# A change to a kernel

A Trainium2 kernel in raw Bass. Each change is traced through the code before it is run; then its result is given, and at the end why.

## The inputs

From the reference program:

~~~python
kernel_name = 'mk_adj_resnorm_d2_adj_512_52d435'
~~~

The reference program's inputs, by name, type and shape:

~~~text
x: float32 [128, 128, 512]
adj: int32 [128, 128, 128]
L0_gnn_W1: float32 [512, 1024]
L0_gnn_att_src1: float32 [4, 256]
L0_gnn_att_dst1: float32 [4, 256]
L0_gnn_b1: float32 [1024]
L0_gnn_W2: float32 [1024, 512]
L0_gnn_att_src2: float32 [1, 512]
L0_gnn_att_dst2: float32 [1, 512]
L0_gnn_b2: float32 [512]
L1_gnn_W: float32 [512, 512]
L1_gnn_a: float32 [1024, 1]
~~~

## The kernel

This version passes the check below.

~~~python
from contextlib import ExitStack
import concourse.bass as bass
from concourse import mybir
F32 = mybir.dt.float32
F32R = mybir.dt.float32r
BF16 = mybir.dt.bfloat16
I32 = mybir.dt.int32
ALU = mybir.AluOpType
ACT = mybir.ActivationFunctionType
AX = mybir.AxisListType
P = 128
MASKED = -9e15
SLOPE = 0.2
EPS = 1e-5
def resnorm_gat_kernel(nc, x, x_t, adj_t, w1, a_src1, a_dst1, b1, w2, a_src2, a_dst2, b2, w3, a3, out):
    B, N, D = x.shape
    H, F = a_src1.shape
    HF = H * F
    assert N == P and D % P == 0 and F == 256 and D == 512
    KT1, KT2, KT3 = D // P, HF // P, D // P
    C1 = HF + 2 * H
    C1P = C1 // 3
    C2 = D + 4
    C2P = C2 // 2
    S1 = HF - 2 * C1P
    S2 = D - C2P
    LOOP_FROM, LOOP_TO, STEPS = 6, B - 4, B + 4
    with ExitStack() as ctx:
        def sb(name, shape, dt=F32):
            return ctx.enter_context(nc.sbuf_tensor(name, shape, dt))
        def sem(name):
            return ctx.enter_context(nc.semaphore(name))
        ident = sb("ident", [P, P])
        not_eye = sb("not_eye", [P, P], BF16)
        minus_one = sb("minus_one", [P, 1])
        w1_hi, w1_lo = sb("w1_hi", [P, KT1, C1], F32R), sb("w1_lo", [P, KT1, C1], F32R)
        w2_hi, w2_lo = sb("w2_hi", [P, KT2, C2], F32R), sb("w2_lo", [P, KT2, C2], F32R)
        w3_hi, w3_lo = sb("w3_hi", [P, KT3, C2], F32R), sb("w3_lo", [P, KT3, C2], F32R)
        b1_rows = sb("b1_rows", [P, C1])
        b2_rows = sb("b2_rows", [P, D])
        w_raw = sb("w_raw", [P, 3, HF])
        wa1, wa2, wa3 = sb("wa1", [P, KT1, 2 * H]), sb("wa2", [P, KT2, 4]), sb("wa3", [P, KT3, 4])
        xt = sb("xt", [P, 2, D])
        xt_hi, xt_lo = sb("xt_hi", [P, 2, D], F32R), sb("xt_lo", [P, 2, D], F32R)
        x_in, x_b2 = sb("x_in", [P, 2, D]), sb("x_b2", [P, 2, D])
        adj = sb("adj", [P, 2, N], I32)
        mask0, mask1 = sb("mask0", [P, 2, N], BF16), sb("mask1", [P, 2, N], BF16)
        mask_t = sb("mask_t", [P, N], BF16)
        att1, att2, att3 = sb("att1", [P, 2 * H]), sb("att2", [P, 2]), sb("att3", [P, 2])
        xl = sb("xl", [P, C1])
        xl_hi, xl_lo = sb("xl_hi", [P, HF], F32R), sb("xl_lo", [P, HF], F32R)
        z1, e1, p1 = sb("z1", [P, H * N]), sb("e1", [P, H * N]), sb("p1", [P, H, N])
        p1_split = sb("p1_split", [P, H, 2, N], F32R)
        nmax1 = sb("nmax1", [P, H])
        den1, rden1 = sb("den1", [P, H]), sb("rden1", [P, H])
        p1_n = sb("p1_n", [P, H, N])
        o_hi = sb("o_hi", [P, HF // P, N])
        o1, ex, h = sb("o1", [P, HF]), sb("ex", [P, HF]), sb("h", [P, HF])
        ht_hi, ht_lo = sb("ht_hi", [P, HF], F32R), sb("ht_lo", [P, HF], F32R)
        x2 = sb("x2", [P, C2])
        x2_hi, x2_lo = sb("x2_hi", [P, C2], F32R), sb("x2_lo", [P, C2], F32R)
        z2, e2, p2 = sb("z2", [P, N]), sb("e2", [P, N]), sb("p2", [P, N])
        p2_hi, p2_lo = sb("p2_hi", [P, N], F32R), sb("p2_lo", [P, N], F32R)
        nmax2 = sb("nmax2", [P, 1])
        den2, rden2 = sb("den2", [P, 1]), sb("rden2", [P, 1])
        y2, x1 = sb("y2", [P, D]), sb("x1", [P, 2, D])
        x1_hi, x1_lo = sb("x1_hi", [P, D], F32R), sb("x1_lo", [P, D], F32R)
        wh = sb("wh", [P, C2])
        wh_hi, wh_lo = sb("wh_hi", [P, C2], F32R), sb("wh_lo", [P, C2], F32R)
        z3, e3, p3 = sb("z3", [P, N]), sb("e3", [P, N]), sb("p3", [P, N])
        p3_hi, p3_lo = sb("p3_hi", [P, N], F32R), sb("p3_lo", [P, N], F32R)
        nmax3 = sb("nmax3", [P, 1])
        den3, rden3 = sb("den3", [P, 1]), sb("rden3", [P, 1])
        relu3, x1_relu3, y3 = sb("relu3", [P, D]), sb("x1_relu3", [P, D]), sb("y3", [P, D])
        res = sb("res", [P, 2, D])
        ln2, ln3 = sb("ln2", [P, 16]), sb("ln3", [P, 16])
        wide = ctx.enter_context(nc.psum_tensor("wide", [P, 3, 512], F32))
        pair = ctx.enter_context(nc.psum_tensor("pair", [P, 2, 512], F32))
        heads = ctx.enter_context(nc.psum_tensor("heads", [P, 2, 512], F32))
        score = ctx.enter_context(nc.psum_tensor("score", [P, 512], F32))
        heads_parts = heads[:, :, :].rearrange("p b (t a n) -> p (b t) a n", a=2, n=N)
        vectors1_in, vectors2_in, vectors3_in, bias_in = map(
            sem, ("vectors1_in", "vectors2_in", "vectors3_in", "bias_in"))
        raw_in = [sem(f"raw_in_{u}") for u in range(KT1 + KT2 // 2 + KT3 // 2)]
        xt_in, x_in_s, adj_in, res_out = (
            [sem(f"{n}_{c}") for c in range(2)] for n in ("xt_in", "x_in_s", "adj_in", "res_out"))
        ident_zero, ident_made, consts_made = sem("ident_zero"), sem("ident_made"), sem("consts_made")
        pads_made, w_hi_made, w_lo_made, product_made = map(sem, ("pads_made", "w_hi_made", "w_lo_made", "product_made"))
        wa_hi_made, wa_lo_made = sem("wa_hi_made"), sem("wa_lo_made")
        (xt_hi_s, xt_lo_s, x_b2_s, mask_t_s, mask0_s, mask1_s) = map(
            sem, ("xt_hi_s", "xt_lo_s", "x_b2_s", "mask_t_s", "mask0_s", "mask1_s"))
        (xw1_s, bcast1_s, pt1_s, av1_s) = map(sem, ("xw1_s", "bcast1_s", "pt1_s", "av1_s"))
        (hw2_s, bcast2_s, pt2_s, av2_s, x1t_s) = map(sem, ("hw2_s", "bcast2_s", "pt2_s", "av2_s", "x1t_s"))
        (xw3_s, bcast3_s, av3_s) = map(sem, ("xw3_s", "bcast3_s", "av3_s"))
        (att1_s, xl_s, xl_hi_s, xl_lo_s) = map(sem, ("att1_s", "xl_s", "xl_hi_s", "xl_lo_s"))
        (nmax1_s, z1_s, e1_s, p1_s, rden1_s, p1_hi_s, p1_lo_s) = map(
            sem, ("nmax1_s", "z1_s", "e1_s", "p1_s", "rden1_s", "p1_hi_s", "p1_lo_s"))
        (p1_n_s, o_hi_s, o1_s, ex_s, h_s, ht_hi_s, ht_lo_s) = map(sem, ("p1_n_s", "o_hi_s", "o1_s", "ex_s", "h_s", "ht_hi_s", "ht_lo_s"))
        x2_s, wh_s = sem("x2_s"), sem("wh_s")
        (att2_s, x2_hi_s, x2_lo_s, nmax2_s, z2_s, e2_s, p2_s, rden2_s, p2_hi_s, p2_lo_s) = map(
            sem, ("att2_s", "x2_hi_s", "x2_lo_s", "nmax2_s", "z2_s", "e2_s", "p2_s",
                  "rden2_s", "p2_hi_s", "p2_lo_s"))
        (y2_s, bn2_s, mv2_s, ve2_s, lnv2_s, guess2_s, step2_s, factor2_s, rstd2_s, x1_s, x1_hi_s, x1_lo_s) = map(
            sem, ("y2_s", "bn2_s", "mv2_s", "ve2_s", "lnv2_s", "guess2_s", "step2_s", "factor2_s", "rstd2_s",
                  "x1_s", "x1_hi_s", "x1_lo_s"))
        (att3_s, wh_hi_s, wh_lo_s, nmax3_s, z3_s, e3_s, p3_s, rden3_s, p3_hi_s, p3_lo_s) = map(
            sem, ("att3_s", "wh_hi_s", "wh_lo_s", "nmax3_s", "z3_s", "e3_s", "p3_s",
                  "rden3_s", "p3_hi_s", "p3_lo_s"))
        (relu3_s, x1_relu3_s, y3_s, bn3_s, mv3_s, ve3_s, lnv3_s, guess3_s, step3_s, factor3_s, rstd3_s, res_s) = map(
            sem, ("relu3_s", "x1_relu3_s", "y3_s", "bn3_s", "mv3_s", "ve3_s", "lnv3_s", "guess3_s", "step3_s",
                  "factor3_s", "rstd3_s", "res_s"))
        def live(g):
            return not isinstance(g, int) or 0 <= g < B
        def is_step(i, n):
            return isinstance(i, int) and i == n
        def wait(eng, s, g, per=1, short=0):
            if not isinstance(g, int) or g >= 0:
                eng.wait_ge(s, g * per + (per - short))
        def wait_dma(eng, s, g, c):
            if not isinstance(g, int) or g >= 0:
                eng.wait_ge(s[c], 8 * g + (16 - 8 * c))
        def run(eng, step):
            for i in range(LOOP_FROM):
                step(i, i % 2)
            with eng.Fori(LOOP_FROM, LOOP_TO, 2) as i:
                step(i, 0)
                step(i + 1, 1)
            for i in range(LOOP_TO, STEPS):
                step(i, i % 2)
        a1_rows = (h, o1)
        a2_rows, a3_rows = res, x1
        scratch = (y3, relu3, x1_relu3)
        vectors1 = [(r[:, k * F:(k + 1) * F], k * F, F) for r in a1_rows for k in range(H)]
        vectors2 = [(a2_rows[:, j, :], 0, D) for j in range(2)]
        vectors3 = [(a3_rows[:, j, :], 0, D) for j in range(2)]
        W1, W2, W3 = ((1, HF, w1_hi, w1_lo, wa1, vectors1), (2, D, w2_hi, w2_lo, wa2, vectors2),
                      (3, D, w3_hi, w3_lo, wa3, vectors3))
        slots = [w_raw[:, 0], w_raw[:, 1], w_raw[:, 2], xl[:, 0:HF]] + [w_raw[:, u % 3] for u in range(6)]
        parts = []
        for w, src, kts, per in ((W1, w1, KT1, 1), (W2, w2, KT2, 2), (W3, w3, KT3, 2)):
            for kt in range(0, kts, per):
                u = len(parts)
                done = parts[-1][6] + parts[-1][2] * len(parts[-1][0][5]) if parts else 0
                parts.append((w, kt, per, src, slots[u].rearrange("p (t n) -> p t n", t=per),
                              u - (4 if u < 7 else 3), done))
        PARTS1, PARTS2, PARTS3 = range(4), range(4, 8), range(8, 10)
        def products_through(u):
            return parts[u][6] + parts[u][2] * len(parts[u][0][5])
        def wait_weight(eng, us):
            eng.wait_ge(w_hi_made, us[-1] + 1)
            eng.wait_ge(w_lo_made, us[-1] + 1)
            eng.wait_ge(wa_hi_made, parts[us[0]][0][0])
            eng.wait_ge(wa_lo_made, parts[us[0]][0][0])
        block = ctx.enter_context(nc.Block())
        @block.sync
        def _(sp):
            def rows(v, n):
                return v.unsqueeze(0).broadcast_to([P, n])
            def load_part(u):
                _w, kt, n, src, raw, before, _ = parts[u]
                if before >= 0:
                    sp.wait_ge(w_hi_made, before + 1)
                    sp.wait_ge(w_lo_made, before + 1)
                    sp.wait_ge(product_made, products_through(before))
                sp.dma_start(raw, src[kt * P:(kt + n) * P, :].rearrange("(t p) n -> p t n", p=P)).then_inc(raw_in[u], 16)
            def load_xt(g, c):
                if live(g):
                    wait(sp, xt_hi_s, g - 2)
                    wait(sp, xt_lo_s, g - 2)
                    sp.dma_start(xt[:, c, :], x_t[g]).then_inc(xt_in[c], 16)
            def load_x(g, c):
                if live(g):
                    wait(sp, x_b2_s, g - 2)
                    sp.dma_start(x_in[:, c, :], x[g]).then_inc(x_in_s[c], 16)
            def load_adj(g, c):
                if live(g):
                    wait(sp, mask_t_s, g - 2)
                    wait(sp, mask1_s, g - 2)
                    sp.dma_start(adj[:, c, :], adj_t[g]).then_inc(adj_in[c], 16)
            def step(i, c):
                load_x(i, c)
                load_xt(i + 2, c)
                load_adj(i + 1, 1 - c)
                if is_step(i, 0):
                    load_part(PARTS3[1])
                g = i - 4
                if live(g):
                    wait(sp, res_s, g)
                    sp.dma_start(out[g], res[:, c, :]).then_inc(res_out[c], 16)
            load_xt(0, 0)
            load_part(0)
            sp.dma_start(a1_rows[0][:, :], rows(a_src1.rearrange("h f -> (h f)"), HF)).then_inc(vectors1_in, 16)
            sp.dma_start(a1_rows[1][:, :], rows(a_dst1.rearrange("h f -> (h f)"), HF)).then_inc(vectors1_in, 16)
            for u in PARTS1[1:]:
                load_part(u)
            sp.dma_start(a2_rows[:, 0, :], rows(a_src2.rearrange("h f -> (h f)"), D)).then_inc(vectors2_in, 16)
            sp.dma_start(a2_rows[:, 1, :], rows(a_dst2.rearrange("h f -> (h f)"), D)).then_inc(vectors2_in, 16)
            sp.dma_start(b1_rows[:, 0:HF], rows(b1, HF)).then_inc(bias_in, 16)
            sp.dma_start(b2_rows[:, :], rows(b2, D)).then_inc(bias_in, 16)
            load_adj(0, 0)
            load_xt(1, 1)
            sp.dma_start(a3_rows[:, :, :].rearrange("p a b -> p (a b)"),
                         rows(a3.rearrange("f o -> (f o)"), 2 * D)).then_inc(vectors3_in, 16)
            for u in (*PARTS2, PARTS3[0]):
                load_part(u)
            run(sp, step)
            for c in range(2):
                sp.wait_ge(res_out[c], 16 * (B // 2))
        @block.tensor
        def _(pe):
            pe.wait_ge(consts_made, 1)
            def split_matmul(dst, k, kts, lhs, rhs, products=(0, 1, 2)):
                for n in products:
                    a, b = ((0, 0), (0, 1), (1, 0))[n]
                    for ch, d in enumerate(dst):
                        mm = pe.matmul(d, lhs[a], rhs[b](ch), start=(k == 0 and n == 0),
                                       stop=(k == kts - 1 and n == 2), skip_group_check=True)
                return mm
            def xw1(g, c, kts, products=(0, 1, 2)):
                if not live(g):
                    return
                if kts[0] == 0 and products[0] == 0:
                    if isinstance(g, int) and g == 0:
                        wait_weight(pe, PARTS1)
                    wait(pe, xt_hi_s, g)
                    wait(pe, xt_lo_s, g)
                    wait(pe, wh_s, g - 3)
                    wait(pe, p2_lo_s, g - 2)
                for k in kts:
                    mm = split_matmul(
                        [wide[:, ch, 0:C1P] for ch in range(3)], k, KT1,
                        (xt_hi[:, c, k * P:(k + 1) * P], xt_lo[:, c, k * P:(k + 1) * P]),
                        (lambda ch: w1_hi[:, k, ch * C1P:(ch + 1) * C1P],
                         lambda ch: w1_lo[:, k, ch * C1P:(ch + 1) * C1P]), products)
                if kts[-1] == KT1 - 1:
                    mm.then_inc(xw1_s, 1)
            def hw2(g, kts):
                if not live(g):
                    return
                if kts[0] == 0:
                    if isinstance(g, int) and g == 0:
                        wait_weight(pe, PARTS2)
                    wait(pe, y2_s, g - 1)
                    wait(pe, z3_s, g - 2)
                for k in kts:
                    if k in (0, KT2 // 2):
                        half = 1 if k == 0 else 0
                        wait(pe, ht_hi_s, g, 2, half)
                        wait(pe, ht_lo_s, g, 2, half)
                    mm = split_matmul(
                        [pair[:, ch, 0:C2P] for ch in range(2)], k, KT2,
                        (ht_hi[:, k * P:(k + 1) * P], ht_lo[:, k * P:(k + 1) * P]),
                        (lambda ch: w2_hi[:, k, ch * C2P:(ch + 1) * C2P],
                         lambda ch: w2_lo[:, k, ch * C2P:(ch + 1) * C2P]))
                if kts[-1] == KT2 - 1:
                    mm.then_inc(hw2_s, 1)
            def xw3(g, kts):
                if not live(g):
                    return
                if kts[0] == 0:
                    if isinstance(g, int) and g == 0:
                        wait_weight(pe, PARTS3)
                    wait(pe, x1_hi_s, g)
                    wait(pe, x1_lo_s, g)
                    if not isinstance(g, int) or g + 2 < B:
                        wait(pe, xl_s, g + 2)
                for k in kts:
                    mm = split_matmul(
                        [wide[:, ch, 0:C2P] for ch in range(2)], k, KT3,
                        (x1_hi[:, k * P:(k + 1) * P], x1_lo[:, k * P:(k + 1) * P]),
                        (lambda ch: w3_hi[:, k, ch * C2P:(ch + 1) * C2P],
                         lambda ch: w3_lo[:, k, ch * C2P:(ch + 1) * C2P]))
                if kts[-1] == KT3 - 1:
                    mm.then_inc(xw3_s, 1)
            def spread(dst, col, n, done):
                for k in range(n):
                    mm = pe.matmul(dst[:, k * N:(k + 1) * N], col[:, k:k + 1].broadcast_to([P, P]), ident[:, :],
                                   is_transpose=True, start=(k == 0), stop=(k == n - 1), skip_group_check=True)
                mm.then_inc(done, 1)
            def bcast1(g):
                if live(g):
                    wait(pe, att1_s, g)
                    wait(pe, p1_lo_s, g - 1)
                    spread(score, att1, H, bcast1_s)
            def bcast2(g):
                if live(g):
                    wait(pe, att2_s, g)
                    wait(pe, x1_lo_s, g - 1)
                    spread(wide[:, 2, :], att2, 1, bcast2_s)
            def bcast3(g):
                if live(g):
                    wait(pe, att3_s, g)
                    if not isinstance(g, int) or g + 1 < B:
                        wait(pe, x2_s, g + 1)
                    spread(pair[:, 1, :], att3, 1, bcast3_s)
            def pt1(g):
                if live(g):
                    wait(pe, p1_n_s, g)
                    for k in range(H):
                        mm = pe.transpose(score[:, k * N:(k + 1) * N], p1_n[:, k, :], ident[:, :])
                    mm.then_inc(pt1_s, 1)
            def pt2(g):
                if live(g):
                    wait(pe, p2_s, g)
                    pe.transpose(wide[:, 2, 0:N], p2[:, :], ident[:, :]).then_inc(pt2_s, 1)
            def av1(g, half):
                if live(g):
                    if half == 0:
                        wait(pe, p1_hi_s, g)
                        wait(pe, p1_lo_s, g)
                        wait(pe, xl_hi_s, g)
                        wait(pe, xl_lo_s, g)
                        wait(pe, y3_s, g - 3)
                    else:
                        wait(pe, o1_s, g, 2, 1)
                    for t in range(4):
                        f = half * 4 + t
                        for n, v in enumerate((xl_hi, xl_lo)):
                            mm = pe.matmul(heads[:, t // 2, (t % 2) * 2 * N:(t % 2 + 1) * 2 * N],
                                           v[:, f * P:(f + 1) * P],
                                           p1_split[:, f * P // F].rearrange("p a b -> p (a b)"),
                                           start=(t % 2 == 0 and n == 0), stop=(t % 2 == 1 and n == 1),
                                           skip_group_check=True)
                    mm.then_inc(av1_s, 1)
            def av_wide(dst, p_hi, p_lo, v_hi, v_lo, done):
                for n, (a, b) in enumerate(((p_hi, v_hi), (p_hi, v_lo), (p_lo, v_hi))):
                    mm = pe.matmul(dst, a[:, :], b[:, 0:D], start=(n == 0), stop=(n == 2))
                mm.then_inc(done, 1)
            def av2(g):
                if live(g):
                    wait(pe, p2_hi_s, g)
                    wait(pe, p2_lo_s, g)
                    wait(pe, x2_hi_s, g)
                    wait(pe, x2_lo_s, g)
                    av_wide(pair[:, 0, :], p2_hi, p2_lo, x2_hi, x2_lo, av2_s)
            def x1t(g, c):
                if live(g):
                    wait(pe, x1_s, g)
                    if not isinstance(g, int) or g + 2 < B:
                        wait(pe, xl_s, g + 2)
                    for k in range(KT3):
                        mm = pe.transpose(wide[:, 2, k * P:(k + 1) * P], x1[:, c, k * P:(k + 1) * P],
                                          ident[:, :])
                    mm.then_inc(x1t_s, 1)
            def av3(g):
                if live(g):
                    wait(pe, p3_hi_s, g)
                    wait(pe, p3_lo_s, g)
                    wait(pe, wh_hi_s, g)
                    wait(pe, wh_lo_s, g)
                    if not isinstance(g, int) or g + 2 < B:
                        wait(pe, o1_s, g + 2, 2)
                    av_wide(heads[:, 0, :], p3_hi, p3_lo, wh_hi, wh_lo, av3_s)
            def step(i, c):
                xw1(i, c, [0], (0, 1))
                av1(i - 1, 1)
                xw1(i, c, [0], (2,))
                xw1(i, c, [1, 2, 3])
                hw2(i - 1, [0])
                bcast1(i)
                hw2(i - 1, [1, 2, 3])
                av3(i - 3)
                hw2(i - 1, [4, 5])
                x1t(i - 2, c)
                hw2(i - 1, [6, 7])
                xw3(i - 2, [0])
                bcast2(i - 1)
                xw3(i - 2, [1])
                pt1(i)
                xw3(i - 2, [2, 3])
                pt2(i - 1)
                av1(i, 0)
                bcast3(i - 2)
                av2(i - 1)
            run(pe, step)
        @block.scalar
        def _(act):
            act.preload_act_table_set("natural_log_exp_and_others")
            def weight_hi(us):
                for u in us:
                    (_, cols, hi, *_), kt, n, _src, raw, _before, _done = parts[u]
                    act.wait_ge(raw_in[u], 16)
                    act.activation(hi[:, kt:kt + n, 0:cols], raw, ACT.Copy).then_inc(w_hi_made, 1)
            def attention_hi(us):
                _, cols, hi, _lo, wa, _vectors = parts[us[0]][0]
                act.wait_ge(product_made, products_through(us[-1]))
                act.wait_ge(pads_made, 3)
                act.activation(hi[:, :, cols:], wa[:, :, :], ACT.Copy).then_inc(wa_hi_made, 1)
            def wh_copy(g):
                if live(g):
                    wait(act, att3_s, g)
                    wait(act, wh_lo_s, g - 1)
                    wait(act, wh_hi_s, g - 1)
                    act.activation(wh[:, :].rearrange("p (a b) -> p a b", a=2), wide[:, 0:2, 0:C2P],
                                   ACT.Copy).then_inc(wh_s, 1)
            def wh_halves(g):
                if live(g):
                    wait(act, wh_s, g)
                    wait(act, av3_s, g - 1)
                    act.activation(wh_hi[:, :], wh[:, :], ACT.Copy).then_inc(wh_hi_s, 1)
            def exp3(g):
                if live(g):
                    wait(act, e3_s, g)
                    wait(act, nmax3_s, g)
                    wait(act, p3_lo_s, g - 1)
                    wait(act, rden3_s, g - 1)
                    act.activation(p3[:, :], e3[:, :], ACT.Exp, bias=nmax3[:, 0:1],
                                   accum_out=den3[:, 0:1]).then_inc(p3_s, 1)
                    wait(act, rden3_s, g)
                    wait(act, av3_s, g - 1)
                    act.activation(p3_hi[:, :], p3[:, :], ACT.Copy, scale=rden3[:, 0:1]).then_inc(p3_hi_s, 1)
            def x1_halves(g):
                if live(g):
                    wait(act, x1t_s, g)
                    wait(act, xw3_s, g - 1)
                    act.activation(x1_hi[:, :], wide[:, 2, :], ACT.Copy).then_inc(x1_hi_s, 1)
            def ht_halves(g, half):
                if live(g):
                    cols = slice(half * 512, (half + 1) * 512)
                    wait(act, h_s, g, 2, 1 - half)
                    wait(act, hw2_s, g - 1)
                    act.activation(ht_hi[:, cols], h[:, cols], ACT.Copy, bias=-1.0).then_inc(ht_hi_s, 1)
            def xt_halves(g, c):
                if live(g):
                    wait_dma(act, xt_in, g, c)
                    wait(act, xw1_s, g - 2)
                    act.activation(xt_hi[:, c, :], xt[:, c, :], ACT.Copy).then_inc(xt_hi_s, 1)
            def root_guess(g, ln, ve_s, rstd_s, lnv_s, guess_s):
                if live(g):
                    wait(act, ve_s, g)
                    wait(act, rstd_s, g - 1)
                    act.activation(ln[:, 9:10], ln[:, 8:9], ACT.Ln).then_inc(lnv_s, 1)
                    wait(act, lnv_s, g)
                    act.activation(ln[:, 10:11], ln[:, 9:10], ACT.Exp, scale=-0.5).then_inc(guess_s, 1)
            def relu_part3(g):
                if live(g):
                    wait(act, av3_s, g)
                    wait(act, x1_relu3_s, g - 1)
                    act.activation(relu3[:, :], heads[:, 0, :], ACT.Relu, scale=1.0 - SLOPE).then_inc(relu3_s, 1)
            def xl_halves(g):
                if live(g):
                    wait(act, xl_s, g)
                    wait(act, av1_s, g - 1, 2)
                    act.activation(xl_hi[:, :], xl[:, 0:HF], ACT.Copy).then_inc(xl_hi_s, 1)
            def exp1(g):
                if live(g):
                    wait(act, e1_s, g)
                    wait(act, nmax1_s, g)
                    wait(act, p1_n_s, g - 1)
                    wait(act, rden1_s, g - 1)
                    for k in range(H):
                        act.activation(p1[:, k, :], e1[:, k * N:(k + 1) * N], ACT.Exp, bias=nmax1[:, k:k + 1],
                                       accum_out=den1[:, k:k + 1]).then_inc(p1_s, 1)
            def p1_halves(g):
                if live(g):
                    wait(act, pt1_s, g)
                    wait(act, av1_s, g - 1, 2)
                    act.activation(p1_split[:, :, 0, :], score[:, :].rearrange("p (k s) -> p k s", k=H),
                                   ACT.Copy).then_inc(p1_hi_s, 1)
            def x2_copy(g):
                if live(g):
                    wait(act, att2_s, g)
                    wait(act, x2_lo_s, g - 1)
                    wait(act, x2_hi_s, g - 1)
                    act.activation(x2[:, :].rearrange("p (a b) -> p a b", a=2), pair[:, :, 0:C2P],
                                   ACT.Copy).then_inc(x2_s, 1)
            def x2_halves(g):
                if live(g):
                    wait(act, x2_s, g)
                    wait(act, av2_s, g - 1)
                    act.activation(x2_hi[:, :], x2[:, :], ACT.Copy).then_inc(x2_hi_s, 1)
            def exp2(g):
                if live(g):
                    wait(act, e2_s, g)
                    wait(act, nmax2_s, g)
                    wait(act, pt2_s, g - 1)
                    wait(act, rden2_s, g - 1)
                    act.activation(p2[:, :], e2[:, :], ACT.Exp, bias=nmax2[:, 0:1],
                                   accum_out=den2[:, 0:1]).then_inc(p2_s, 1)
            def p2_halves(g):
                if live(g):
                    wait(act, pt2_s, g)
                    wait(act, av2_s, g - 1)
                    act.activation(p2_hi[:, :], wide[:, 2, 0:N], ACT.Copy).then_inc(p2_hi_s, 1)
            def heads_hi(g, half):
                if live(g):
                    wait(act, av1_s, g, 2, 1 - half)
                    wait(act, o1_s, g - 1, 2)
                    act.activation(o_hi[:, half * 4:half * 4 + 4, :], heads_parts[:, :, 0, :], ACT.Copy,
                                   bias=1.0).then_inc(o_hi_s, 1)
            def elu_exp(g, half):
                if live(g):
                    cols = slice(half * 512, (half + 1) * 512)
                    wait(act, o1_s, g, 2, 1 - half)
                    wait(act, h_s, g - 1, 2)
                    act.activation(ex[:, cols], o1[:, cols], ACT.Exp, bias=minus_one[:, 0:1]).then_inc(ex_s, 1)
            def step(i, c):
                heads_hi(i - 1, 0)
                wh_halves(i - 3)
                elu_exp(i - 1, 0)
                heads_hi(i - 1, 1)
                ht_halves(i - 1, 0)
                elu_exp(i - 1, 1)
                exp3(i - 3)
                root_guess(i - 2, ln2, ve2_s, rstd2_s, lnv2_s, guess2_s)
                root_guess(i - 4, ln3, ve3_s, rstd3_s, lnv3_s, guess3_s)
                ht_halves(i - 1, 1)
                xt_halves(i + 1, 1 - c)
                xl_halves(i)
                relu_part3(i - 3)
                x1_halves(i - 2)
                exp1(i)
                if is_step(i, 0):
                    attention_hi(PARTS2)
                x2_copy(i - 1)
                x2_halves(i - 1)
                p1_halves(i)
                exp2(i - 1)
                p2_halves(i - 1)
                wh_copy(i - 2)
                if is_step(i, 0):
                    weight_hi(PARTS3[1:])
                if is_step(i, 1):
                    attention_hi(PARTS3)
            xt_halves(0, 0)
            weight_hi(PARTS1)
            attention_hi(PARTS1)
            weight_hi(PARTS2)
            weight_hi(PARTS3[:1])
            run(act, step)
        @block.vector
        def _(dve):
            def attention_columns(us, vectors_in):
                dve.wait_ge(vectors_in, 16 if vectors_in is vectors3_in else 2 * 16)
                for u in us:
                    (_, _cols, _hi, _lo, wa, vectors), kt, n, _src, raw, _before, q = parts[u]
                    dve.wait_ge(raw_in[u], 16)
                    for t in range(n):
                        for j, (vec, at, length) in enumerate(vectors):
                            if q >= len(scratch):
                                dve.wait_ge(product_made, q - len(scratch) + 1)
                            dve.tensor_tensor_reduce(scratch[q % len(scratch)][:, 0:length],
                                                     raw[:, t, at:at + length], vec, 1.0, 0.0, ALU.mult,
                                                     ALU.add, wa[:, kt + t, j:j + 1]).then_inc(product_made, 1)
                            q += 1
            def masked_scores(g, z, src, att, mask, mask_s, bc_s, e_s, z_s, heads_of=1):
                if live(g):
                    wait(dve, bc_s, g)
                    wait(dve, mask_s, g)
                    wait(dve, e_s, g - 1)
                    for k in range(heads_of):
                        last = dve.scalar_tensor_tensor(
                            out=z[:, k * N:(k + 1) * N], in0=src[:, k * N:(k + 1) * N],
                            scalar=att[:, heads_of + k:heads_of + k + 1], in1=mask, op0=ALU.add, op1=ALU.add)
                    last.then_inc(z_s, 1)
            def negative_max(g, e, nmax, e_s, nmax_s, p_s, per):
                if live(g):
                    wait(dve, e_s, g)
                    wait(dve, p_s, g - 1, per)
                    dve.tensor_reduce(nmax, e, AX.X, ALU.max, negate=True).then_inc(nmax_s, 1)
            def leaky(g, z, e, z_s, e_s, p_s, per):
                if live(g):
                    wait(dve, z_s, g)
                    wait(dve, p_s, g - 1, per)
                    dve.scalar_tensor_tensor(out=e, in0=z, scalar=SLOPE, in1=z,
                                             op0=ALU.mult, op1=ALU.max).then_inc(e_s, 1)
            def mask_of(dst, g, c, done):
                wait_dma(dve, adj_in, g, c)
                dve.tensor_scalar(dst, adj[:, c, :], 0.0, MASKED, ALU.is_le, ALU.mult).then_inc(done, 1)
            def make_mask1(g, c):
                if live(g):
                    wait(dve, z3_s, g - 2)
                    mask_of(mask1[:, c, :], g, c, mask1_s)
            def make_mask_t(g, c):
                if live(g):
                    wait(dve, mask0_s, g - 1)
                    mask_of(mask_t[:, :], g, c, mask_t_s)
            def att_wh(g):
                if live(g):
                    wait(dve, xw3_s, g)
                    wait(dve, z3_s, g - 1)
                    dve.tensor_copy(att3[:, :], wide[:, 1, S2:S2 + 2]).then_inc(att3_s, 1)
            def sum_heads(g, half):
                if live(g):
                    wait(dve, o_hi_s, g, 2, 1 - half)
                    wait(dve, ex_s, g - 1, 2)
                    wait(dve, h_s, g - 1, 2)
                    dve.tensor_tensor(o1[:, half * 512:(half + 1) * 512].rearrange("p (t n) -> p t n", n=N),
                                      heads_parts[:, :, 1, :], o_hi[:, half * 4:half * 4 + 4, :],
                                      ALU.add).then_inc(o1_s, 1)
            def elu(g, half):
                if live(g):
                    wait(dve, ex_s, g, 2, 1 - half)
                    wait(dve, ht_hi_s, g - 1, 2)
                    wait(dve, ht_lo_s, g - 1, 2)
                    cols = slice(half * 512, (half + 1) * 512)
                    dve.scalar_tensor_tensor(out=h[:, cols], in0=ex[:, cols], scalar=1.0, in1=o1[:, cols],
                                             op0=ALU.min, op1=ALU.max).then_inc(h_s, 1)
            def residual2(g, c):
                if live(g):
                    wait(dve, av2_s, g)
                    wait(dve, x_b2_s, g)
                    wait(dve, rden2_s, g)
                    wait(dve, x1_s, g - 1)
                    dve.scalar_tensor_tensor(out=y2[:, :], in0=pair[:, 0, :], scalar=rden2[:, 0:1],
                                             in1=x_b2[:, c, :], op0=ALU.mult, op1=ALU.add).then_inc(y2_s, 1)
            def statistics(g, ln, y, y_s, mv_s, bn_s):
                if live(g):
                    wait(dve, y_s, g)
                    wait(dve, mv_s, g - 1)
                    dve.bn_stats(ln[:, 0:6], y[:, :]).then_inc(bn_s, 1)
            def mean_variance(g, ln, bn_s, done_s, mv_s):
                if live(g):
                    dve.wait_ge(bias_in, 2 * 16)
                    wait(dve, bn_s, g)
                    wait(dve, done_s, g - 1)
                    dve.bn_aggr(ln[:, 6:8], ln[:, 0:6]).then_inc(mv_s, 1)
            def add_eps(g, ln, mv_s, step_s, ve_s):
                if live(g):
                    wait(dve, mv_s, g)
                    wait(dve, step_s, g - 1)
                    dve.tensor_scalar(ln[:, 8:9], ln[:, 7:8], EPS, None, ALU.add).then_inc(ve_s, 1)
            def newton_step(g, ln, guess_s, factor_s, step_s):
                if live(g):
                    wait(dve, guess_s, g)
                    wait(dve, factor_s, g - 1)
                    dve.scalar_tensor_tensor(out=ln[:, 11:12], in0=ln[:, 10:11], scalar=ln[:, 10:11],
                                             in1=ln[:, 8:9], op0=ALU.mult, op1=ALU.mult).then_inc(step_s, 1)
            def newton_factor(g, ln, step_s, rstd_s, factor_s):
                if live(g):
                    wait(dve, step_s, g)
                    wait(dve, rstd_s, g - 1)
                    dve.tensor_scalar(ln[:, 12:13], ln[:, 11:12], -0.5, 1.5, ALU.mult,
                                      ALU.add).then_inc(factor_s, 1)
            def newton_root(g, ln, factor_s, done_s, rstd_s):
                if live(g):
                    wait(dve, factor_s, g)
                    wait(dve, done_s, g - 1)
                    dve.tensor_tensor(ln[:, 13:14], ln[:, 12:13], ln[:, 10:11], ALU.mult).then_inc(rstd_s, 1)
            def normalise2(g, c):
                if live(g):
                    wait(dve, rstd2_s, g)
                    wait(dve, x1_relu3_s, g - 2)
                    dve.tensor_scalar(x1[:, c, :], y2[:, :], ln2[:, 6:7], ln2[:, 13:14],
                                      ALU.subtract, ALU.mult).then_inc(x1_s, 1)
            def denominator(g, den, rden, p_s, per, used_s, rden_s):
                if live(g):
                    wait(dve, p_s, g, per)
                    wait(dve, used_s, g - 1)
                    dve.reciprocal(rden[:, :], den[:, :]).then_inc(rden_s, 1)
            def p3_rest(g):
                if live(g):
                    wait(dve, p3_hi_s, g)
                    wait(dve, av3_s, g - 1)
                    dve.scalar_tensor_tensor(out=p3_lo[:, :], in0=p3[:, :], scalar=rden3[:, 0:1], in1=p3_hi[:, :],
                                             op0=ALU.mult, op1=ALU.subtract).then_inc(p3_lo_s, 1)
            def x1_rest(g):
                if live(g):
                    wait(dve, x1_hi_s, g)
                    wait(dve, xw3_s, g - 1)
                    dve.tensor_tensor(x1_lo[:, :], wide[:, 2, :], x1_hi[:, :], ALU.subtract).then_inc(x1_lo_s, 1)
            def ht_rest(g, halves):
                if live(g):
                    for half in halves:
                        cols = slice(half * 512, (half + 1) * 512)
                        wait(dve, ht_hi_s, g, 2, 1 - half)
                        wait(dve, hw2_s, g - 1)
                        dve.scalar_tensor_tensor(out=ht_lo[:, cols], in0=h[:, cols], scalar=-1.0,
                                                 in1=ht_hi[:, cols], op0=ALU.add, op1=ALU.subtract).then_inc(ht_lo_s, 1)
            def residual3(g):
                if live(g):
                    wait(dve, x1_relu3_s, g)
                    wait(dve, res_s, g - 1)
                    dve.scalar_tensor_tensor(out=y3[:, :], in0=heads[:, 0, :], scalar=SLOPE, in1=x1_relu3[:, :],
                                             op0=ALU.mult, op1=ALU.add).then_inc(y3_s, 1)
            def normalise3(g, c):
                if live(g):
                    wait(dve, rstd3_s, g)
                    wait_dma(dve, res_out, g - 2, c)
                    dve.tensor_scalar(res[:, c, :], y3[:, :], ln3[:, 6:7], ln3[:, 13:14],
                                      ALU.subtract, ALU.mult).then_inc(res_s, 1)
            def att_xl(g):
                if live(g):
                    wait(dve, xw1_s, g)
                    wait(dve, bcast1_s, g - 1)
                    wait(dve, z1_s, g - 1)
                    dve.tensor_copy(att1[:, :], wide[:, 2, S1:S1 + 2 * H]).then_inc(att1_s, 1)
            def bias_xl(g):
                if live(g):
                    wait(dve, xl_hi_s, g - 1)
                    wait(dve, xl_lo_s, g - 1)
                    dve.tensor_tensor(xl[:, :].rearrange("p (a b) -> p a b", a=3), wide[:, :, 0:C1P],
                                      b1_rows[:, :].rearrange("p (a b) -> p a b", a=3),
                                      ALU.add).then_inc(xl_s, 1)
            def att_h(g):
                if live(g):
                    wait(dve, hw2_s, g)
                    wait(dve, z2_s, g - 1)
                    dve.tensor_copy(att2[:, :], pair[:, 1, S2:S2 + 2]).then_inc(att2_s, 1)
            def p1_rest(g):
                if live(g):
                    wait(dve, p1_hi_s, g)
                    wait(dve, av1_s, g - 1, 2)
                    dve.tensor_tensor(p1_split[:, :, 1, :], score[:, :].rearrange("p (k s) -> p k s", k=H),
                                      p1_split[:, :, 0, :], ALU.subtract).then_inc(p1_lo_s, 1)
            def p2_rest(g):
                if live(g):
                    wait(dve, p2_hi_s, g)
                    wait(dve, av2_s, g - 1)
                    dve.tensor_tensor(p2_lo[:, :], wide[:, 2, 0:N], p2_hi[:, :], ALU.subtract).then_inc(p2_lo_s, 1)
            def step(i, c):
                sum_heads(i - 1, 0)
                residual2(i - 2, c)
                leaky(i - 3, z3[:, :], e3[:, :], z3_s, e3_s, p3_s, 1)
                elu(i - 1, 0)
                negative_max(i - 3, e3[:, :], nmax3[:, :], e3_s, nmax3_s, p3_s, 1)
                statistics(i - 2, ln2, y2, y2_s, mv2_s, bn2_s)
                sum_heads(i - 1, 1)
                mean_variance(i - 2, ln2, bn2_s, x1_s, mv2_s)
                ht_rest(i - 1, [0])
                add_eps(i - 2, ln2, mv2_s, step2_s, ve2_s)
                make_mask1(i - 1, 1 - c)
                elu(i - 1, 1)
                denominator(i - 3, den3, rden3, p3_s, 1, p3_lo_s, rden3_s)
                att_xl(i)
                p3_rest(i - 3)
                bias_xl(i)
                newton_step(i - 2, ln2, guess2_s, factor2_s, step2_s)
                newton_step(i - 4, ln3, guess3_s, factor3_s, step3_s)
                newton_factor(i - 2, ln2, step2_s, rstd2_s, factor2_s)
                ht_rest(i - 1, [1])
                newton_root(i - 2, ln2, factor2_s, x1_s, rstd2_s)
                masked_scores(i, z1, score, att1, mask0[:, c, :], mask0_s, bcast1_s, e1_s, z1_s, H)
                normalise2(i - 2, c)
                leaky(i, z1[:, :], e1[:, :], z1_s, e1_s, p1_s, H)
                negative_max(i, e1[:, :].rearrange("p (k s) -> p k s", k=H), nmax1[:, :], e1_s, nmax1_s, p1_s, H)
                x1_rest(i - 2)
                newton_factor(i - 4, ln3, step3_s, rstd3_s, factor3_s)
                make_mask_t(i + 1, 1 - c)
                newton_root(i - 4, ln3, factor3_s, res_s, rstd3_s)
                normalise3(i - 4, c)
                if is_step(i, 1):
                    attention_columns(PARTS3[1:], vectors3_in)
                if is_step(i, 0):
                    attention_columns(PARTS2[3:], vectors2_in)
                denominator(i, den1, rden1, p1_s, H, p1_n_s, rden1_s)
                att_h(i - 1)
                residual3(i - 3)
                masked_scores(i - 1, z2, wide[:, 2, 0:N], att2, mask0[:, 1 - c, :], mask0_s, bcast2_s, e2_s, z2_s)
                leaky(i - 1, z2[:, :], e2[:, :], z2_s, e2_s, p2_s, 1)
                negative_max(i - 1, e2[:, :], nmax2[:, :], e2_s, nmax2_s, p2_s, 1)
                p1_rest(i)
                att_wh(i - 2)
                p2_rest(i - 1)
                denominator(i - 1, den2, rden2, p2_s, 1, y2_s, rden2_s)
                statistics(i - 3, ln3, y3, y3_s, mv3_s, bn3_s)
                mean_variance(i - 3, ln3, bn3_s, res_s, mv3_s)
                masked_scores(i - 2, z3, pair[:, 1, 0:N], att3, mask1[:, c, :], mask1_s, bcast3_s, e3_s, z3_s)
                add_eps(i - 3, ln3, mv3_s, step3_s, ve3_s)
                if is_step(i, 0):
                    attention_columns(PARTS3[:1], vectors3_in)
            dve.memset(b1_rows[:, HF:C1], 0.0).then_inc(pads_made, 1)
            dve.memset(wa2[:, :, 2:4], 0.0).then_inc(pads_made, 1)
            dve.memset(wa3[:, :, 2:4], 0.0).then_inc(pads_made, 1)
            attention_columns(PARTS1, vectors1_in)
            make_mask_t(0, 0)
            attention_columns(PARTS2[:3], vectors2_in)
            dve.wait_ge(bias_in, 2 * 16)
            dve.wait_ge(pads_made, 3)
            run(dve, step)
        @block.gpsimd
        def _(pool):
            pool.memset(ident[:, :], 0.0).then_inc(ident_zero, 1)
            pool.memset(minus_one[:, :], -1.0)
            pool.wait_ge(ident_zero, 1)
            pool.affine_select(out=ident[:, :], in_=ident[:, :], compare_op=ALU.not_equal, fill=1.0, base=0,
                               pattern=[[-1, P]], channel_multiplier=1).then_inc(ident_made, 1)
            pool.wait_ge(ident_made, 1)
            pool.tensor_scalar(not_eye[:, :], ident[:, :], -1.0, 1.0, ALU.mult, ALU.add).then_inc(consts_made, 1)
            def weight_lo(us):
                for u in us:
                    (_, cols, hi, lo, *_), kt, n, _src, raw, _before, _done = parts[u]
                    pool.wait_ge(w_hi_made, u + 1)
                    pool.tensor_tensor(lo[:, kt:kt + n, 0:cols], raw, hi[:, kt:kt + n, 0:cols],
                                       ALU.subtract).then_inc(w_lo_made, 1)
            def attention_lo(us):
                number, cols, hi, lo, wa, _vectors = parts[us[0]][0]
                pool.wait_ge(wa_hi_made, number)
                pool.tensor_tensor(lo[:, :, cols:], wa[:, :, :], hi[:, :, cols:], ALU.subtract).then_inc(wa_lo_made, 1)
            def residual_bias(g, c):
                if live(g):
                    wait_dma(pool, x_in_s, g, c)
                    wait(pool, y2_s, g - 2)
                    pool.tensor_tensor(x_b2[:, c, :], x_in[:, c, :], b2_rows[:, :], ALU.add).then_inc(x_b2_s, 1)
            def residual_relu(g, c):
                if live(g):
                    wait(pool, relu3_s, g)
                    wait(pool, x1_s, g)
                    wait(pool, y3_s, g - 1)
                    pool.tensor_tensor(x1_relu3[:, :], x1[:, c, :], relu3[:, :], ALU.add).then_inc(x1_relu3_s, 1)
            def make_mask0(g, c):
                if live(g):
                    wait(pool, mask_t_s, g)
                    wait(pool, z2_s, g - 2)
                    pool.tensor_tensor(mask0[:, c, :], mask_t[:, :], not_eye[:, :], ALU.mult).then_inc(mask0_s, 1)
            def xl_rest(g):
                if live(g):
                    wait(pool, xl_hi_s, g)
                    wait(pool, av1_s, g - 1, 2)
                    pool.tensor_tensor(xl_lo[:, :], xl[:, 0:HF], xl_hi[:, :], ALU.subtract).then_inc(xl_lo_s, 1)
            def xt_rest(g, c):
                if live(g):
                    wait(pool, xt_hi_s, g)
                    wait(pool, xw1_s, g - 2)
                    pool.tensor_tensor(xt_lo[:, c, :], xt[:, c, :], xt_hi[:, c, :], ALU.subtract).then_inc(xt_lo_s, 1)
            def wh_rest(g):
                if live(g):
                    wait(pool, wh_hi_s, g)
                    wait(pool, av3_s, g - 1)
                    pool.tensor_tensor(wh_lo[:, :], wh[:, :], wh_hi[:, :], ALU.subtract).then_inc(wh_lo_s, 1)
            def x2_rest(g):
                if live(g):
                    wait(pool, x2_hi_s, g)
                    wait(pool, av2_s, g - 1)
                    pool.tensor_tensor(x2_lo[:, :], x2[:, :], x2_hi[:, :], ALU.subtract).then_inc(x2_lo_s, 1)
            def normalise_p1(g):
                if live(g):
                    wait(pool, rden1_s, g)
                    wait(pool, pt1_s, g - 1)
                    pool.tensor_tensor(p1_n[:, :, :], p1[:, :, :], rden1[:, :].unsqueeze(2).broadcast_to([P, H, N]),
                                       ALU.mult).then_inc(p1_n_s, 1)
            def step(i, c):
                wh_rest(i - 3)
                xt_rest(i + 1, 1 - c)
                residual_bias(i - 1, 1 - c)
                xl_rest(i)
                residual_relu(i - 3, 1 - c)
                normalise_p1(i)
                x2_rest(i - 1)
                make_mask0(i + 1, 1 - c)
                if is_step(i, 0):
                    attention_lo(PARTS2)
                    weight_lo(PARTS3)
                if is_step(i, 1):
                    attention_lo(PARTS3)
            xt_rest(0, 0)
            weight_lo(PARTS1)
            attention_lo(PARTS1)
            pool.wait_ge(consts_made, 1)
            make_mask0(0, 0)
            weight_lo(PARTS2)
            pool.wait_ge(bias_in, 2 * 16)
            run(pool, step)
def kernel(x, adj, L0_gnn_W1, L0_gnn_att_src1, L0_gnn_att_dst1, L0_gnn_b1, L0_gnn_W2, L0_gnn_att_src2,
           L0_gnn_att_dst2, L0_gnn_b2, L1_gnn_W, L1_gnn_a):
    import numpy as np
    import concourse.bacc as bacc
    from concourse.bass_utils import run_bass_kernel_spmd
    x, adj = np.asarray(x), np.asarray(adj)
    B, N, D = x.shape
    given = {
        "x": x,
        "x_t": x.reshape(B, N, D // P, P).transpose(0, 3, 2, 1).reshape(B, P, D),
        "adj_t": adj.transpose(0, 2, 1),
        "w1": L0_gnn_W1, "a_src1": L0_gnn_att_src1, "a_dst1": L0_gnn_att_dst1, "b1": L0_gnn_b1,
        "w2": L0_gnn_W2, "a_src2": L0_gnn_att_src2, "a_dst2": L0_gnn_att_dst2, "b2": L0_gnn_b2,
        "w3": L1_gnn_W, "a3": L1_gnn_a,
    }
    nc = bacc.Bacc("TRN2", target_bir_lowering=False, num_devices=1)
    arrays, args = {}, {}
    for name, a in given.items():
        a = np.ascontiguousarray(a)
        arrays[f"in_{name}"] = a
        args[name] = nc.dram_tensor(f"in_{name}", a.shape, mybir.dt.from_np(a.dtype), kind="ExternalInput").ap()
    args["out"] = nc.dram_tensor("out", (B, N, D), F32, kind="ExternalOutput").ap()
    resnorm_gat_kernel(nc, **args)
    r = run_bass_kernel_spmd(nc, [arrays], core_ids=[0])
    return r.results[0]["out"]
~~~

## The check

Each version is built for the chip and then run in the instruction-level simulator with its race detector on. The run must end, and the outputs must be finite and agree with the reference within bounds. A version can fail by a data race, a semaphore race, a deadlock, NaN or inf, wrong values, a read of memory that it has not written, or a refusal by the build. The simulator fills memory that was never written with NaN and refuses most reads of bytes that still belong to an earlier tile.

## Change 1, to the kernel above

~~~diff
--- before.py
+++ after.py
@@ -360,9 +360,9 @@
                 bcast1(i)
                 hw2(i - 1, [1, 2, 3])
                 av3(i - 3)
-                hw2(i - 1, [4, 5])
+                hw2(i - 1, [4])
                 x1t(i - 2, c)
-                hw2(i - 1, [6, 7])
+                hw2(i - 1, [5, 6, 7])
                 xw3(i - 2, [0])
                 bcast2(i - 1)
                 xw3(i - 2, [1])
@@ -726,7 +726,6 @@
                 p3_rest(i - 3)
                 bias_xl(i)
                 newton_step(i - 2, ln2, guess2_s, factor2_s, step2_s)
-                newton_step(i - 4, ln3, guess3_s, factor3_s, step3_s)
                 newton_factor(i - 2, ln2, step2_s, rstd2_s, factor2_s)
                 ht_rest(i - 1, [1])
                 newton_root(i - 2, ln2, factor2_s, x1_s, rstd2_s)
@@ -734,21 +733,22 @@
                 normalise2(i - 2, c)
                 leaky(i, z1[:, :], e1[:, :], z1_s, e1_s, p1_s, H)
                 negative_max(i, e1[:, :].rearrange("p (k s) -> p k s", k=H), nmax1[:, :], e1_s, nmax1_s, p1_s, H)
-                x1_rest(i - 2)
+                newton_step(i - 4, ln3, guess3_s, factor3_s, step3_s)
                 newton_factor(i - 4, ln3, step3_s, rstd3_s, factor3_s)
                 make_mask_t(i + 1, 1 - c)
-                newton_root(i - 4, ln3, factor3_s, res_s, rstd3_s)
-                normalise3(i - 4, c)
+                x1_rest(i - 2)
                 if is_step(i, 1):
                     attention_columns(PARTS3[1:], vectors3_in)
                 if is_step(i, 0):
                     attention_columns(PARTS2[3:], vectors2_in)
+                newton_root(i - 4, ln3, factor3_s, res_s, rstd3_s)
                 denominator(i, den1, rden1, p1_s, H, p1_n_s, rden1_s)
                 att_h(i - 1)
                 residual3(i - 3)
                 masked_scores(i - 1, z2, wide[:, 2, 0:N], att2, mask0[:, 1 - c, :], mask0_s, bcast2_s, e2_s, z2_s)
                 leaky(i - 1, z2[:, :], e2[:, :], z2_s, e2_s, p2_s, 1)
                 negative_max(i - 1, e2[:, :], nmax2[:, :], e2_s, nmax2_s, p2_s, 1)
+                normalise3(i - 4, c)
                 p1_rest(i)
                 att_wh(i - 2)
                 p2_rest(i - 1)
~~~

### Trace

1. The diff, hunk by hunk.
   - PE step: `hw2(i - 1, [4, 5])`/`[6, 7]` becomes `[4]`/`[5, 6, 7]`, so `x1t(i - 2, c)` issues one k earlier. This touches `pair`, `wide` bank 2 and `hw2_s`, `x1t_s`.
   - DVE step: `newton_step(i - 4, ln3, ...)` moves from just after the ln2 newton_step to just before the ln3 newton_factor. This touches `ln3` column 11 and `guess3_s`, `step3_s`.
   - DVE step: `x1_rest(i - 2)` moves below `make_mask_t(i + 1, 1 - c)`. This touches `x1_lo`, `wide` bank 2 and `x1_lo_s`.
   - DVE step: `newton_root(i - 4, ln3, ...)` moves below the `is_step` blocks, before `denominator(i, den1, ...)`. This touches `ln3` column 13 and `rstd3_s`.
   - DVE step: `normalise3(i - 4, c)` moves below the layer-2 `negative_max`, before `p1_rest(i)`. This touches `res`, `y3` and `res_s`.

2. PE split. Does any k lose its wait? `if k in (0, KT2 // 2)` with KT2 = 8 fires at k = 0 and k = 4. k = 4 is still the first of `[4]`, and the halves it waits for stay ready for 5, 6, 7. `if kts[-1] == KT2 - 1` still fires once, for `[5, 6, 7]`. Accumulation order over k in `pair` is unchanged, and x1t writes `wide` bank 2, a different bank. Its own waits, `wait(pe, x1_s, g)` and `wait(pe, xl_s, g + 2)`, travel with it.

3. Could the earlier x1t block hw2 in a cycle? It needs `normalise2(i - 2, c)` and `bias_xl(i)` on DVE. These need nothing that hw2 for k = 5 produces: `att_h`, which waits `hw2_s`, is later in the DVE order. No cycle here.

4. newton_step for ln3. It waits `guess3_s` at g = i-4. `root_guess(i - 4, ln3, ...)` on ACT waits `ve3_s`, incremented by `add_eps(i - 3, ln3, ...)` at the end of the previous DVE step. newton_factor follows and waits `step3_s`, so the chain keeps its order.

5. x1_rest. It waits `x1_hi_s`. ACT's `x1_halves(i - 2)` follows `relu_part3(i - 3)`, which needs `av3_s` and `x1_relu3_s` of the previous graph. The newly earlier `make_mask_t(i + 1)` waits `mask0_s` for g = i, which Pool's `make_mask0(i)` gives in step i-1, and an adj load that SP issues in step i. `load_adj(i + 1)` waits `mask_t_s` and `mask1_s` of i-1; `make_mask1(i - 1, ...)` sits earlier in the DVE step. That closes. PE's xw3 just waits longer for `x1_lo_s`.

6. newton_root moved. It waits `factor3_s` at i-4 and `res_s` at i-5, whose normalise3 ran in step i-1. Its only consumer is normalise3, still after it. That holds.

7. normalise3 moved past `residual3(i - 3)`. Does residual3 depend on it? residual3(g) has
   `wait(dve, x1_relu3_s, g)` and `wait(dve, res_s, g - 1)`,
   and it overwrites `y3`, which normalise3(g - 1) reads. With g = i-3, g-1 = i-4, the very graph that `normalise3(i - 4, c)` finishes in the same step. Only normalise3 increments `res_s`.

8. By trips:
   - i = 3: residual3(0) has g-1 = -1, so no `res_s` wait; normalise3(-1) is not live. It passes.
   - i = 4: residual3(1) issues `dve.wait_ge(res_s, 1)`. normalise3(0), the first increment of `res_s`, comes after it in DVE's order, following masked_scores, leaky and negative_max. `res_s` is 0 at that point.
   - Steps 0 to 5 are unrolled by `range(LOOP_FROM)` with LOOP_FROM = 6, so this trip is executed as static code.

   The Trainium skill describes the VectorE queue as strict FIFO, so normalise3(0) cannot overtake the wait. Nothing on another engine increments `res_s`.

9. Does anything fail before step 4 reaches residual3? In step 1 the `attention_columns(PARTS3[1:], ...)` block still precedes any use of `y3`, `relu3` and `x1_relu3` as layer-3 buffers, which begins at i = 3. In step 4, newton_root(0) and the ln3 chain complete before the block. No new unordered access appears: the y3 conflict is guarded by the wait that now never passes.

10. After the block, DVE stands at `res_s >= 1`. SP's `wait(sp, res_s, g)` for the first output row block also stands, and PE, ACT and Pool run out of DVE increments soon after. No output is ever stored.

11. Ranking: the self-wait on `res_s` in step 4 is certain on every schedule, while the other moves close on their own waits. The forecast is a deadlock with DVE waiting for an increment queued behind itself.

Verdict before the run: it deadlocks (chance of passing: 2 in 100).

### Result

The version deadlocked.

~~~text
DeadlockException: Deadlock detected!
simulate(): machine quiescent with 9 timeline(s) still parked — deadlock:
  Core 0: DVE waits for an instruction of its own.
  The program has branches, so an instruction said to be still to come may never run.
  Core 0: DVE is stuck at I-4026 (TensorScalarPtr, kernel.py:674): res_s (Sem212) is 0 and must be >= 1. DVE I-4038 (TensorScalarPtr, kernel.py:680) would add 1, but comes 7 instructions after this wait, on the same engine; 11 more instructions would add to it.
  Core 0: SP is stuck at I-127 (DMACopy, kernel.py:189): res_s (Sem212) is 0 and must be >= 1. DVE I-4038 (TensorScalarPtr, kernel.py:680) would add 1, but comes 7 instructions after I-4026, where DVE is stuck; 11 more instructions would add to it.
  Core 0: PE is stuck at I-974 (Matmult, kernel.py:305): p2_s (Sem175) is 3 and must be >= 4. ACT I-2755 (Activation, kernel.py:478) would add 1, but comes 2 instructions after I-2753, where ACT is stuck; 8 more instructions would add to it.
  Core 0: ACT is stuck at I-2753 (EventSemaphore, just before kernel.py:478): e2_s (Sem174) is 3 and must be >= 4. DVE I-4033 (TensorScalarPtr, kernel.py:565) would add 1, but comes 4 instructions after I-4026, where DVE is stuck; 8 more instructions would add to it.
  Core 0: PL is stuck at I-5536 (TensorTensor, kernel.py:805): z2_s (Sem173) is 3 and must be >= 4. DVE I-4030 (TensorScala
~~~

## Trying a fix

Steps 7 and 8 found it: DVE I-4026, `residual3(1)`, awaits `res_s` 1 at value 0, while I-4038, `normalise3(0)`, comes 7 instructions after that wait. The increment must precede `residual3`; placing it directly before keeps most of the intended delay.

~~~diff
--- before.py
+++ after.py
@@ -745,9 +745,9 @@
                 denominator(i, den1, rden1, p1_s, H, p1_n_s, rden1_s)
                 att_h(i - 1)
+                normalise3(i - 4, c)
                 residual3(i - 3)
                 masked_scores(i - 1, z2, wide[:, 2, 0:N], att2, mask0[:, 1 - c, :], mask0_s, bcast2_s, e2_s, z2_s)
                 leaky(i - 1, z2[:, :], e2[:, :], z2_s, e2_s, p2_s, 1)
                 negative_max(i - 1, e2[:, :], nmax2[:, :], e2_s, nmax2_s, p2_s, 1)
-                normalise3(i - 4, c)
                 p1_rest(i)
                 att_wh(i - 2)
~~~

`normalise3(i - 4, c)` now supplies `res_s` before `residual3(i - 3)` waits for it and overwrites `y3`. It still follows `newton_root`, and its `res_out` wait concerns an output two graphs older. `mean_variance(i - 3)` also stays behind it. The remaining risk is a fault in the moved `x1_rest` or the earlier `x1t` that the deadlock hid, but their waits close without a cycle. Chance of passing: 94 in 100.

The patched version passed the check.

The pass confirms that `residual3(i - 3)` now gets the `res_s` increment that it waits for; the patched version was not run on a chip. The patch cures the fault by order alone and adds no wait. It gives up the delay of `normalise3(i - 4, c)` past `residual3` and the layer-2 `masked_scores`, `leaky` and `negative_max`. In step 4 and later it keeps only the delay past `denominator(i, den1, ...)` and `att_h(i - 1)`, two of the six calls, so it does not keep most of the intended delay. The change's other moves passed together; none was tested alone.

## Why change 1 failed

The rule that decides is the code's own wait, `wait(dve, res_s, g - 1)` in `residual3`, combined with the strict FIFO order that the Trainium skill gives for VectorE: an increment queued behind its own wait never comes. Before the change, `normalise3(i - 4, c)` stood above `residual3(i - 3)` in the same step. A chip would hang too, since the skill's page on debugging hangs lists an unsatisfiable semaphore wait as a cause.

The trace in hindsight. Steps 7 and 8 decided it: they matched the wait to graph i-4 and found the first failing trip, i = 4. The pass of the patched version, which keeps the PE split and the moved `newton_step`, `x1_rest` and `newton_root`, agrees with steps 2 to 6 in the simulator. Step 10 foresaw the stalls downstream of DVE.

To carry over. When an instruction that increments a semaphore is moved later on an in-order engine, check every wait on that semaphore it passes, with the graph offsets of both calls worked out, since a g - 1 wait may name the very graph being moved. Check also the waits of the other instructions it passes: one of them may need another engine that itself waits for the moved increment.
